# A change to a kernel

A Trainium2 kernel in raw Bass for eight cores. Each change is traced through the code before it is run; then its result is given, and at the end why.

## The inputs

The reference program's inputs, by name, type and shape, before any split over the cores:

~~~text
L0_attn_hidden_states: float32 [8, 2048, 2048]
L0_attn_Wq: float32 [2048, 2048]
L0_attn_Wk: float32 [2048, 2048]
L0_attn_Wv: float32 [2048, 2048]
L0_attn_Wb: float32 [2048, 2048]
L0_attn_Wo: float32 [2048, 2048]
L0_ffn_W_g: float32 [8192, 2048]
L0_ffn_W_u: float32 [8192, 2048]
L0_ffn_W_d: float32 [2048, 8192]
~~~

## The kernel

This version passes the check below. Parts that the changes do not touch are left out, as marked.

~~~python
import contextlib
import numpy as np
import concourse.bass as bass
import concourse.mybir as mybir
from concourse.bass_utils import run_bass_kernel_spmd
F32 = mybir.dt.float32
F16 = mybir.dt.float16
BF16 = mybir.dt.bfloat16
F8 = mybir.dt.float8e4
AF = mybir.ActivationFunctionType
ALU = mybir.AluOpType
AX = mybir.AxisListType
S = 2048
D = 2048
FH = 8192
LN_EPS = 1e-5
RMS_EPS = 1e-8
MAGIC = 12582912.0
PSCALE = 2.0 ** -18
STEPS = 32
BLOCKS = [b // 2 + 8 * (b % 2) for b in range(16)]
GROUPS = [(0, 0, 0), (0, 1, 0), (0, 0, 1), (0, 1, 1)]
GROUPS += [(hp, m, nt) for hp in range(1, 32) for m in (0, 1) for nt in (0, 1)]
LAST_GROUP = {2 * hp + m: g for g, (hp, m, nt) in enumerate(GROUPS)}
SIGNS = {0: [(1, q) for q in range(4)], 3: [(2, q) for q in range(4)]}
SIGNS.update({g: [(g // 2 + 1, 2 * (g % 2)), (g // 2 + 1, 2 * (g % 2) + 1)] for g in range(4, 126)})
QORDER = (2, 3, 0, 1)
SLOTS = {4 + 7 * k + i // 2: [(2 * k + (i + j) // 4, (i + j) % 4) for j in (0, 1)]
         for k in range(16) for i in (0, 2, 4, 6)}
OUTER_P = (0, 1, 5, 4, 6, 2, 3)
OUTER_W = (0, 2, 5, 4, 3, 1, 6)
OUTER_ADD = ((), ("u1",), ("u1",), ("u2",), ("v",), ("v", "u2"), ("u3",))
OUTER_TO = (("u1",), ("h11",), ("u2",), ("v",), (), ("h22", "u3"), ())
OUTER_END = {1: (0, 0), 4: (0, 1), 5: (1, 1), 6: (1, 0)}
ROWS = (4, 6)
INNER = (("a11", 0, False), ("a12", 4, False), ("s2", 0, True), ("a21", 0, True), ("s1", 4, False),
         ("a12", 0, False), ("a22", 4, False))
W_ORDER = (0, 4, 1, 2, 3)
TILES = ((0, 0), (1, 1), (0, 1), (1, 0))
RING = 12
def result_table():
    out, n_slot, n_x, stored, count = [], 0, 0, {}, [0] * 16
    loaded, user = [0] * 8, [None] * 8
    for o in range(7):
        for k in range(16):
            nt, dn = TILES[k // 4]
            i = 16 * o + k
            r = dict(o=o, k=k, nt=nt, dn=dn, j=k % 4, slots=[], adds=[], x=None, free=[])
            for _ in range(max(1, len(OUTER_TO[o]))):
                if o in ROWS and k >= 12:
                    slot = k
                else:
                    slot = n_slot % RING
                    n_slot += 1
                r["slots"].append(slot)
                r["free"].append(count[slot])
            for m, name in enumerate(OUTER_ADD[o]):
                u = (2 * k + m) % 8 if len(OUTER_ADD[o]) == 2 else k % 4
                loaded[u] += 1
                left = count[8 + u] if u >= 4 else 0
                r["adds"].append(dict(u=u, nth=loaded[u], user=user[u], left=left, name=name,
                                      stored=stored[name, nt, dn, k % 4]))
                user[u] = i
            if o in OUTER_END:
                r["x"] = n_x
                n_x += 1
            for name, slot in zip(OUTER_TO[o], r["slots"]):
                count[slot] += 1
                stored[name, nt, dn, k % 4] = (slot, count[slot])
            if o in ROWS:
                count[r["slots"][0]] += 1
            r["y"] = list(count)
            out.append(r)
    return out, stored
RESULTS, STORED = result_table()
def build():
    nc = bass.Bass("TRN2", target_bir_lowering=False)
    def dram(name, shape, dt, kind="Internal"):
        return nc.dram_tensor(name, shape, dt, kind=kind).ap()
    x_h = dram("x", [S, D], F32, "ExternalInput")
    xt_h = dram("xt", [4, 128, 16, 512], F32, "ExternalInput")
    wa_h = dram("wa", [8, 128, 16384], F32, "ExternalInput")
    wo_h = dram("wo", [128, 16, 2048], F32, "ExternalInput")
    wgu_h = dram("wgu", [64, 4, 128, 1024], F32, "ExternalInput")
    wd_h = dram("wd", [32, 4, 128, 1024], F32, "ExternalInput")
    cst_h = dram("cst", [128, 512], F32, "ExternalInput")
    y_h = dram("y", [S, D], F32, "ExternalOutput")
    so = dram("so", [16, 128, 16, 128], BF16)
    x1d = dram("x1d", [S, D], F32)
    pod = dram("pod", [7, 2, 128, 32, 512], F16)
    tbd = dram("tbd", [7, 7, 128, 16, 512], F8)
    acc = {n: dram(n, [2, 4, 128, 1024], F32) for n in ("u1", "u2", "u3", "v", "h11", "h22")}
    with contextlib.ExitStack() as stack:
        def sem(name):
            return stack.enter_context(nc.semaphore(name))
        def psum(name):
            return stack.enter_context(nc.psum_tensor(name, [128, 512], F32))
        def place(parts):
            out = {}
            with contextlib.ExitStack() as phase:
                for name, shape, dt in parts:
                    out[name] = phase.enter_context(nc.sbuf_tensor(name, shape, dt))
            return out
        pb = [psum(f"pb{i}") for i in range(8)]
        identf = stack.enter_context(nc.sbuf_tensor("identf", [128, 128], F32))
        onesf = stack.enter_context(nc.sbuf_tensor("onesf", [128, 128], F32))
        ident16 = stack.enter_context(nc.sbuf_tensor("ident16", [128, 128], F16))
        identb = stack.enter_context(nc.sbuf_tensor("identb", [128, 128], BF16))
        dq = stack.enter_context(nc.sbuf_tensor("dq", [128, 16], F32))
        cons = stack.enter_context(nc.sbuf_tensor("cons", [128, 4], F32))
        sm = stack.enter_context(nc.sbuf_tensor("sm", [128, 2, 40], F32))
        diag = stack.enter_context(nc.sbuf_tensor("diag", [128, 128], F32))
        mask = stack.enter_context(nc.sbuf_tensor("mask", [128, 256], F32))
        mv = stack.enter_context(nc.sbuf_tensor("mv", [128, 16, 2], F32))
        fin = stack.enter_context(nc.sbuf_tensor("fin", [128, 3, 16], F32))
        dsc = stack.enter_context(nc.sbuf_tensor("dsc", [128, 16], F32))
        eps_ln, eps_rms, magic = cons[:, 0:1], cons[:, 1:2], cons[:, 2:3]
        A = place([(f"x_fm{t}", [128, 16, 512], BF16) for t in range(4)]
                  + [(f"wset{i}", [128, 16384], BF16) for i in range(2)]
                  + [("qk", [128, 2, 2, 2, 512], BF16), ("k_tok", [128, 2, 4, 256], BF16),
                     ("u_tok", [128, 2, 4, 256], BF16), ("sig", [128, 2, 256], F32), ("att", [128, 2, 256], BF16),
                     ("state", [128, 2, 256], BF16), ("o_sb", [128, 2, 4, 256], BF16), ("wds", [128, 3, 1024], F32),
                     ("tb", [128, 4, 7, 1024], F8), ("ts", [128, 3, 7, 512], F8)])
        x_fm = [A[f"x_fm{t}"] for t in range(4)]
        wset = [A[f"wset{i}"] for i in range(2)]
        qk, k_tok, u_tok, sig, att = A["qk"], A["k_tok"], A["u_tok"], A["sig"], A["att"]
        state, o_sb, wds, tb, ts = A["state"], A["o_sb"], A["wds"], A["tb"], A["ts"]
        F = place([("_f0", [128, 16, 512], BF16), ("wqs", [128, 4096], F32), ("xs", [128, 16, 512], F32),
# ... lines 129 to 131 left out
        B = place([("wo_hi", [128, 8, 2048], BF16), ("xo0", [128, 4, 8, 512], F16), ("wo_lo", [128, 8, 2048], BF16),
# ... lines 133 to 139 left out
        C = place([("xt0", [128, 4, 8, 512], F16), ("_xo0", [128, 4, 8, 512], F16), ("xt1", [128, 2, 8, 512], F16),
# ... lines 141 to 145 left out
        def xop(nt, k):
            if k < 4:
                return xo[nt][:, k, :, :]
            if nt == 0:
                return C["xt0"][:, k - 4, :, :]
            return C["xt0"][:, 3, :, :] if k == 4 else C["xt1"][:, k - 5, :, :]
        E = place([("pa0", [128, 16, 512], F16), ("wb0", [128, 16, 512], F8), ("wb1", [128, 16, 512], F8),
# ... lines 153 to 160 left out
        L = place([("hrow", [128, 4, 1024], F32), ("_l1", [128, 2, 16, 512], F8), ("_l2", [128, 3, 16, 512], F16),
# ... lines 162 to 217 left out
        a_sum = sem("a_sum")
        pm = sem("pm")
        rc = sem("rc")
        cv = sem("cv")
        gm = sem("gm")
        sl = sem("sl")
        pv = sem("pv")
        p_out = [sem(f"p_out{i}") for i in range(2)]
        pa_in = [sem(f"pa_in{i}") for i in range(6)]
        wb_in = [sem(f"wb_in{i}") for i in range(5)]
        p31_in = [sem(f"p31_in{i}") for i in range(2)]
        s_sum = sem("s_sum")
        iv_mm = sem("iv_mm")
# ... lines 231 to 245 left out
        PLACE = []
        pl = dict(a11=0, a12=1, a21=2, a22=3, s1=4, s2=5)
        for _ in range(7):
            PLACE.append(pl)
            pl = dict(a11=pl["a11"], a12=pl["s2"], a21=pl["a21"], a22=pl["s1"], s1=pl["a12"], s2=pl["a22"])
        def p_place(o, name):
            return pa[PLACE[o][name]]
        def p_loaded(e, o, name):
            k = PLACE[o][name]
            n = sum(PLACE[i][a] == k for i in range(o + 1) for a in ("a11", "a12", "a21", "a22"))
            e.wait_ge(pa_in[k], 16 * n)
        def blk_of(r):
            return OUTER_END[r["o"]][0] * 8 + r["nt"] * 4 + r["j"]
        def result_place(slot):
            return ct[:, slot, :] if slot < RING else uld[:, slot - 8, :]
        def row_tiles(o, i):
            return [r for r in RESULTS[16 * o:16 * o + 16] if (r["nt"], r["j"]) == (i // 4, i % 4)]
        X_USE = [i for i, r in enumerate(RESULTS) if r["x"] is not None]
        def sync_program(e):
            e.dma_start(mask[:, :], cst_h[:, 0:256]).then_inc(cst_in, 16)
            e.dma_start(identf[:, :], cst_h[:, 256:384]).then_inc(cst_in, 16)
            for i in range(4):
                e.dma_start(xs[:, 4 * i:4 * i + 4, :], xt_h[0, :, 4 * i:4 * i + 4, :]).then_inc(xs_in[i], 16)
                e.dma_start(wqs[:, 1024 * i:1024 * (i + 1)], wa_h[0, :, 1024 * i:1024 * (i + 1)]).then_inc(wqs_in[i], 16)
            for i in range(2):
                e.dma_start(ks[:, 2048 * i:2048 * (i + 1)], wa_h[0, :, 4096 + 2048 * i:4096 + 2048 * (i + 1)]
                            ).then_inc(ks_in[i], 16)
            for i in range(4):
                e.dma_start(vbs[:, 2048 * i:2048 * (i + 1)], wa_h[0, :, 8192 + 2048 * i:8192 + 2048 * (i + 1)]
                            ).then_inc(vbs_in[i], 16)
            for i in range(4):
                e.wait_ge(x_cast, i + 1)
                e.dma_start(xs[:, 4 * i:4 * i + 4, :], xt_h[1, :, 4 * i:4 * i + 4, :]).then_inc(xs_in[i], 16)
            def load_wds(i):
                if i >= 128:
                    return
                if i >= 3:
                    e.wait_ge(wd_sgn, i - 2)
                e.dma_start(wds[:, i % 3, :], wd_h[i // 4, i % 4, :, :]).then_inc(wds_in[i % 3], 16)
            def store_so(s):
                hg, t = s // 4, s % 4
                e.wait_ge(o_ev, 4 * (s + 1))
                dst = so[t * 4:(t + 1) * 4, :, hg * 2:(hg + 1) * 2, :].transpose([1, 0, 2, 3]).rearrange(
                    "p c h j -> p c (h j)")
                e.dma_start(dst, o_sb[:, s % 2, :, :]).then_inc(so_out[s % 2], 16)
            def store_pair(k):
                e.wait_ge(wd_sum, 12 * (k + 1))
                i, j = (2 * k) % 4, (2 * k + 1) % 4
                for n, src, done in ((4, ts[:, 0, :, :], ts_out), (2, ts[:, 1, :, :], ts_out), (6, ts[:, 2, :, :], ts_out),
                                     (0, tb[:, i, :, 0:512], tb_out[i]), (3, tb[:, i, :, 512:1024], tb_out[i]),
                                     (1, tb[:, j, :, 0:512], tb_out[j]), (5, tb[:, j, :, 512:1024], tb_out[j])):
                    e.dma_start(tbd[:, n, :, k, :].transpose([1, 0, 2]), src).then_inc(done, 16)
            def load_ob(b):
                t = BLOCKS[b]
                if b == 0:
                    for i in range(4):
                        e.wait_ge(tb_out[i], 32 * 8)
                    e.wait_ge(ts_out, 48 * 16)
                if b >= 2:
                    e.wait_ge(wo_mm, 4 * (b - 1))
                s = 28 + t // 4
                e.wait_ge(so_out[s % 2], 16 * (s // 2 + 1))
                e.dma_start(ob[b % 2][:, :, :], so[t, :, :, :]).then_inc(ob_in[b % 2], 16)
            def load_xh(b):
                t = BLOCKS[b]
                if b >= 3:
                    e.wait_ge(x1_out[b % 3], 16 * (b // 3))
                    e.wait_ge(qf_made, b - 2)
                e.dma_start(xh[b % 3][:, :], x_h[t * 128:(t + 1) * 128, :]).then_inc(xh_in[b % 3], 16)
            def load_stg(i):
                u, q = i // 4, QORDER[i % 4]
                if i >= 2:
                    e.wait_ge(sgn, i - 1)
                e.dma_start(stg[:, i % 2, :], wgu_h[u, q, :, :]).then_inc(stg_in[i % 2], 16)
            n_in = 3
            for s in range(STEPS):
                if s == 0:
                    e.wait_ge(w_cast, 6)
                    for i in range(3):
                        load_wds(i)
                for slot in range(4):
                    q = 4 * s + slot
                    if slot == 3 and s > 0:
                        store_so(s - 1)
                    if q >= 13 and (q - 13) % 7 == 0 and (q - 13) // 7 < 16:
                        store_pair((q - 13) // 7)
                    for _ in SLOTS.get(q, ()):
                        load_wds(n_in)
                        n_in += 1
            load_ob(0)
            for b in range(3):
                load_xh(b)
            load_ob(1)
            store_so(31)
            e.wait_ge(so_out[1], 256)
            load_stg(0)
            load_stg(1)
            for b in range(16):
                if b + 2 < 16:
                    load_ob(b + 2)
                e.wait_ge(x1_made, b + 1)
                t = BLOCKS[b]
                e.dma_start(x1d[t * 128:(t + 1) * 128, :], xh[b % 3][:, :]).then_inc(x1_out[b % 3], 16)
                if b in (6, 7):
                    load_stg(b - 4)
                if b in (8, 9):
                    load_stg(b - 4)
                if b >= 1 and b + 2 < 16:
                    load_xh(b + 2)
            def store_p(n):
                e.wait_ge(pv, 4 * (n + 1))
                dst = pod[:, n % 2, :, n // 2, :].transpose([1, 0, 2])
                e.dma_start(dst, pp[:, n % 2, :, :]).then_inc(p_out[n % 2], 16)
            n_stg = 6
            for g in range(128):
                if g > 0 and GROUPS[g - 1][1] == 1 and g < 127:
                    store_p(2 * GROUPS[g - 1][0] + GROUPS[g - 1][2])
                for _ in SIGNS.get(g, ()):
                    if n_stg < 256:
                        load_stg(n_stg)
                        n_stg += 1
            def load_p(o, name, lo=0, hi=16):
                nt, kh = int(name[1]) - 1, int(name[2]) - 1
                k = PLACE[o][name]
                e.dma_start(pa[k][:, lo:hi, :], pod[OUTER_P[o], nt, :, kh * 16 + lo:kh * 16 + hi, :]
                            ).then_inc(pa_in[k], 16)
            def load_w(n):
                if n >= 49:
                    return
                k = W_ORDER[n % 5]
                e.dma_start(wb[k][:, :, :], tbd[OUTER_W[n // 7], n % 7, :, :, :]).then_inc(wb_in[k], 16)
            def load_tile(i):
                r = RESULTS[i]
                cols = slice(r["dn"] * 512, (r["dn"] + 1) * 512)
                for a in r["adds"]:
                    slot, count = a["stored"]
                    if a["user"] is not None:
                        e.wait_ge(f_made, a["user"] + 1)
                    if a["left"] > 0:
                        e.wait_ge(ct_out[8 + a["u"]], 16 * a["left"])
                    e.wait_ge(ct_out[slot], 16 * count)
                    e.dma_start(uld[:, a["u"], :], acc[a["name"]][r["nt"], r["j"], :, cols]
                                ).then_inc(uld_in[a["u"]], 16)
                if r["x"] is not None:
                    n = r["x"]
                    dh = OUTER_END[r["o"]][1]
                    row = blk_of(r) * 128
                    if n >= 4:
                        e.wait_ge(f_made, X_USE[n - 4] + 1)
                    e.dma_start(xld[:, n % 4, :], x1d[row:row + 128, dh * 1024 + r["dn"] * 512:
                                                      dh * 1024 + (r["dn"] + 1) * 512]).then_inc(xld_in[n % 4], 16)
            n_load = 0
            def load_to(end):
                nonlocal n_load
                while n_load < min(112, end):
                    load_tile(n_load)
                    n_load += 1
            def store_tile(i):
                r = RESULTS[i]
                cols = slice(r["dn"] * 512, (r["dn"] + 1) * 512)
                e.wait_ge(f_made, i + 1)
                for slot, name in zip(r["slots"], OUTER_TO[r["o"]]):
                    e.dma_start(acc[name][r["nt"], r["j"], :, cols], ct[:, slot, :]).then_inc(ct_out[slot], 16)
                load_to(82 if 78 <= i < 80 else i + 5)
            def store_y(o, i):
                th, dh = OUTER_END[o]
                row = slice(th * 1024 + i * 128, th * 1024 + (i + 1) * 128)
                e.wait_ge(y_made, (0 if o == 4 else 8) + i + 1)
                for r in row_tiles(o, i):
                    lo = dh * 1024 + r["dn"] * 512
                    slot = r["slots"][0]
                    e.dma_start(y_h[row, lo:lo + 512], result_place(slot)).then_inc(ct_out[slot], 16)
            e.wait_ge(gm, 128)
            load_w(1)
            e.wait_ge(pm, 7 * 127)
            for i in (0, 1):
                e.wait_ge(p_out[i], 16 * 31)
            load_p(0, "a11")
            load_w(0)
            load_p(0, "a12", 0, 15)
            load_p(0, "a21")
            store_p(62)
            e.wait_ge(pm, 7 * 128)
            load_p(0, "a22", 0, 15)
            for n in (2, 3, 4):
                load_w(n)
            e.wait_ge(p31_in[1], 16)
            for o in range(6):
                for k in range(7):
                    e.wait_ge(iv_mm, 28 * o + 4 * k + 4)
                    load_w(7 * o + k + 5)
                    if k == 0:
                        e.wait_ge(s_sum, 4 * o + 3)
                        load_p(o + 1, "a11")
                        if o == 5:
                            for i in range(4, 8):
                                store_y(4, i)
                            load_to(84)
                    elif k == 1:
                        for i in range(4):
                            store_tile(16 * o + i)
                    elif k == 2:
                        e.wait_ge(s_sum, 4 * o + 4)
                        load_p(o + 1, "a12")
                    elif k == 3:
                        load_p(o + 1, "a21")
                    elif k == 4:
                        load_p(o + 1, "a22")
                        for i in range(4, 8):
                            store_tile(16 * o + i)
                    else:
                        for i in range(4 * k - 12, 4 * k - 8):
                            store_tile(16 * o + i)
                        if o == 4 and k == 6:
                            for i in range(4):
                                store_y(4, i)
            e.wait_ge(iv_mm, 28 * 6 + 4)
            load_w(47)
            for k in range(4):
                store_tile(96 + k)
            e.wait_ge(iv_mm, 28 * 6 + 8)
            load_w(48)
            for k in range(4, 8):
                store_tile(96 + k)
            for i in range(4):
                store_tile(96 + 8 + i)
                store_y(6, i)
            for i in range(4):
                store_y(6, 4 + i)
            for i in range(2):
                e.wait_ge(hr_out[i], 64)
            e.wait_ge(hl_out, 128)
            for i in range(16):
                e.wait_ge(ct_out[i], 16 * RESULTS[-1]["y"][i])
        def scalar_program(e):
            n_st = 0
            def wd_sign(unit, q):
                n = 4 * unit + q
                e.wait_ge(wds_in[n % 3], 16 * (n // 3 + 1))
                if unit >= 4:
                    e.wait_ge(tb_out[unit % 4], 32 * (unit // 4))
                e.activation(tb[:, unit % 4, q, :], wds[:, n % 3, :], AF.Sign, saturate=False).then_inc(wd_sgn, 1)
            def copy_state(s, c):
                nonlocal n_st
                if s < 0 or (s % 4) * 4 + c == 15:
                    return
                e.wait_ge(st_mm, n_st + 1)
                e.activation(state[:, n_st % 2, :], pb[7][:, 0:256], AF.Copy).then_inc(st_ev, 1)
                n_st += 1
            for i in range(4):
                cols = slice(1024 * i, 1024 * (i + 1))
                e.wait_ge(wqs_in[i], 16)
                e.activation(wset[0][:, cols], wqs[:, cols], AF.Copy).then_inc(w_cast, 1)
            for i in range(2):
                e.wait_ge(ks_in[i], 16)
                e.activation(wset[0][:, 4096 + 2048 * i:4096 + 2048 * (i + 1)], ks[:, 2048 * i:2048 * (i + 1)], AF.Copy
                             ).then_inc(w_cast, 1)
            e.wait_ge(ready, 1)
            for s in range(STEPS):
                def signs(slot):
                    for unit, q in SLOTS.get(4 * s + slot, ()):
                        wd_sign(unit, q)
                def k_copy(h):
                    e.wait_ge(pa_mm, 8 * s + 3 + h)
                    e.activation(qk[:, s % 2, 1, h, :], pb[(2 + h) % 4][:, :], AF.Copy).then_inc(k_ev, 1)
                def sigmoid(j):
                    e.wait_ge(pa_mm, 8 * s + 5 + j)
                    if s * 4 + j >= 2:
                        e.wait_ge(u_ev, s * 4 + j - 1)
                    e.activation(sig[:, j % 2, :], pb[j][:, 256:512], AF.Sigmoid).then_inc(sig_ev, 1)
                copy_state(s - 1, 0)
                signs(0)
                k_copy(0)
                copy_state(s - 1, 1)
                signs(1)
                k_copy(1)
                copy_state(s - 1, 2)
                signs(2)
                sigmoid(0)
                copy_state(s - 1, 3)
                sigmoid(1)
                signs(3)
                e.wait_ge(kt_mm, s + 1)
                e.activation(k_tok[:, s % 2, :, :].rearrange("p a b -> p (a b)"), pb[4][:, :].bitcast(BF16), AF.Copy
                             ).then_inc(kt_ev, 1)
                sigmoid(2)
                sigmoid(3)
            def evict_tr(b, banks):
                t = BLOCKS[b]
                th, nt, jj = t // 8, t % 8 // 4, t % 4
                for kh in range(2):
                    e.wait_ge(tr_mm, 2 * b + kh + 1)
                    e.activation(xo[nt][:, kh * 2 + th, :, jj * 128:(jj + 1) * 128],
                                 pb[banks[kh]][:, :].bitcast(F16).rearrange("p (k j) -> p k j", k=8), AF.Copy
                                 ).then_inc(tr_ev, 1)
                e.wait_ge(db_mm, b + 1)
                e.activation(d_bc[:, th, nt, jj * 128:(jj + 1) * 128], pb[banks[2]][:, 0:128], AF.Copy
                             ).then_inc(db_ev, 1)
            def make_qf(b):
                e.wait_ge(q_scale, b + 1)
                if b > 0:
                    e.wait_ge(xq_made, b)
                e.activation(qf[:, :], xh[b % 3][:, :], AF.Identity, bias=magic, scale=sm[:, b % 2, 35:36]
                             ).then_inc(qf_made, 1)
            def normalize(b):
                m = sm[:, b % 2, :]
                e.wait_ge(ln_var, b + 1)
                e.activation(m[:, 29:30], m[:, 25:26], AF.Sqrt, bias=eps_ln).then_inc(ln_sd, 1)
                e.wait_ge(ln_inv, b + 1)
                e.activation(m[:, 31:32], m[:, 30:31], AF.Sqrt, bias=eps_rms).then_inc(rv_sd, 1)
                e.activation(xh[b % 3][:, :], xh[b % 3][:, :], AF.Identity, bias=m[:, 28:29], scale=m[:, 27:28]
                             ).then_inc(x1_made, 1)
            def sign_weights(u, i):
                n = 4 * u + i
                e.wait_ge(stg_in[n % 2], 16 * (n // 2 + 1))
                if u == 1:
                    e.wait_ge(wo_mm, 64)
                if u >= 2:
                    e.wait_ge(pm, 7 * (LAST_GROUP[u - 2] + 1))
                e.activation(ao[u % 2][:, QORDER[i], :], stg[:, n % 2, :], AF.Sign).then_inc(sgn, 1)
            for b in range(16):
                if b == 0:
                    copy_state(31, 0)
                    copy_state(31, 1)
                    copy_state(31, 2)
                if b >= 2:
                    evict_tr(b - 2, (4, 5, 6))
                if b >= 1:
                    make_qf(b - 1)
                if b == 5:
                    e.wait_ge(so_out[0], 256)
                    sign_weights(0, 0)
                    sign_weights(0, 1)
                if b == 9:
                    sign_weights(0, 2)
                    sign_weights(0, 3)
                normalize(b)
            n_gate = 0
            def copy_r(g, i):
                m = GROUPS[g][1]
                n = 3 * g + i
                e.wait_ge(pm, 7 * g + (1, 3, 5)[i])
                if n >= 4:
                    e.wait_ge(cv, 5 * ((n - 4) // 3) + (1, 2, 4)[(n - 4) % 3])
                e.activation(rr[:, n % 4, :], pb[4 * (g % 2)][:, :], AF.Copy, scale=PSCALE if m else 1.0
                             ).then_inc(rc, 1)
            def silu_pair(g, th):
                nonlocal n_gate
                hp, m, nt = GROUPS[g]
                e.wait_ge(gm, 2 * n_gate + th + 1)
                if hp > 0:
                    e.wait_ge(pv, 4 * (2 * (hp - 1) + nt + 1))
                e.activation(ss[:, nt, th, :, :], cc[:, th, :, :], AF.Silu).then_inc(sl, 1)
                if th == 1:
                    n_gate += 1
            for g in range(128):
                todo = list(SIGNS.get(g, ()))
                copy_r(g, 0)
                if g > 0 and GROUPS[g - 1][1] == 0:
                    if g == 1:
                        e.wait_ge(x1_out[2], 80)
                    silu_pair(g - 1, 0)
                    silu_pair(g - 1, 1)
                copy_r(g, 1)
                if g == 0:
                    evict_tr(14, (4, 5, 6))
                half = (len(todo) + 1) // 2
                for u, i in todo[:half]:
                    sign_weights(u, i)
                if g == 0:
                    make_qf(15)
                if g == 1:
                    evict_tr(15, (0, 1, 2))
                copy_r(g, 2)
                for u, i in todo[half:]:
                    sign_weights(u, i)
            def deviation(first, last, step):
                e.wait_ge(st_var, step)
                e.activation(fin[:, 0, first:last], mv[:, first:last, 1], AF.Sqrt, bias=eps_ln).then_inc(st_sd, 1)
            def block_y(o, i, step):
                n = OUTER_END[o][0] * 8 + i
                e.wait_ge(st_inv, step)
                for r in row_tiles(o, i):
                    t = result_place(r["slots"][0])
                    y = e.activation(t, t, AF.Identity, bias=fin[:, 2, n:n + 1], scale=fin[:, 1, n:n + 1])
                y.then_inc(y_made, 1)
            e.wait_ge(pv, 256)
            e.dma_start(pod[:, 1, :, 31, :].transpose([1, 0, 2]), pp[:, 1, :, :]).then_inc(p_out[1], 16)
            for i in (0, 1):
                e.wait_ge(p_out[i], 16 * 32)
            for nt, name in enumerate(("a12", "a22")):
                e.dma_start(p_place(0, name)[:, 15, :], pod[0, nt, :, 31, :]).then_inc(p31_in[nt], 16)
            for o in range(7):
                for j in range(4):
                    e.wait_ge(iv_mm, 28 * o + j + 1)
                    if o > 0:
                        e.wait_ge(c_ev, 20 * (o - 1) + 16 + j + 1)
                    e.activation(r13[:, j, :], pb[j][:, :], AF.Copy).then_inc(r_ev, 1)
                for j in range(4):
                    e.wait_ge(iv_mm, 28 * o + 8 + j + 1)
                    if o > 0:
                        e.wait_ge(c_ev, 20 * (o - 1) + 12 + j + 1)
                    e.activation(r2[:, j, :], pb[j][:, :], AF.Copy).then_inc(r_ev, 1)
                for j in range(4):
                    e.wait_ge(iv_mm, 28 * o + 12 + j + 1)
                    e.wait_ge(c_ev, 20 * o + j + 1)
                    e.activation(r13[:, j, :], pb[j][:, :], AF.Copy).then_inc(r_ev, 1)
                if o == 4:
                    for h in range(2):
                        deviation(4 * h, 4 * h + 4, h + 1)
                        for i in range(4 * h, 4 * h + 4):
                            block_y(4, i, h + 1)
            for i in range(8):
                deviation(8 + i, 9 + i, 3 + i)
                if i > 0:
                    block_y(6, i - 1, 2 + i)
            block_y(6, 7, 10)
        def tensor_program(e):
            n_st = 0
            def scan_a(s, c):
                if s < 0:
                    return
                n = 4 * s + c
                if c == 0:
                    e.wait_ge(q_ev, 2 * (s + 1))
                    e.wait_ge(k_ev, 2 * (s + 1))
                if n >= 1:
                    e.wait_ge(masked, n)
                for h in range(2):
                    cols = slice(c * 128, (c + 1) * 128)
                    lo = (n % 2) * 256 + h * 128
                    mm = e.matmul(pb[5][:, lo:lo + 128], qk[:, s % 2, 1, h, cols], qk[:, s % 2, 0, h, cols],
                                  start=True, stop=True, skip_group_check=True)
                mm.then_inc(a_mm, 1)
            def scan_b(s, c):
                nonlocal n_st
                if s < 0:
                    return
                n = 4 * s + c
                g = (s % 4) * 4 + c
                if c == 0:
                    e.wait_ge(u_ev, 4 * (s + 1))
                    e.wait_ge(kt_ev, s + 1)
                e.wait_ge(masked, n + 1)
                if n >= 1:
                    e.wait_ge(o_ev, n)
                if n_st > 0:
                    e.wait_ge(st_ev, n_st)
                for h in range(2):
                    lo = (n % 2) * 256 + h * 128
                    u_l = u_tok[:, s % 2, c, h * 128:(h + 1) * 128]
                    mm = e.matmul(pb[6][:, lo:lo + 128], u_l, att[:, n % 2, h * 128:(h + 1) * 128],
                                  start=True, stop=g == 0, skip_group_check=True)
                    if g > 0:
                        mm = e.matmul(pb[6][:, lo:lo + 128], state[:, (n_st - 1) % 2, h * 128:(h + 1) * 128],
                                      qk[:, s % 2, 0, h, c * 128:(c + 1) * 128],
                                      start=False, stop=True, skip_group_check=True)
                mm.then_inc(o_mm, 1)
                if g < 15:
                    for h in range(2):
                        mm = e.matmul(pb[7][:, h * 128:(h + 1) * 128], k_tok[:, s % 2, c, h * 128:(h + 1) * 128],
                                      u_tok[:, s % 2, c, h * 128:(h + 1) * 128], start=g == 0 and h == 0,
                                      stop=g == 14 and h == 1, skip_group_check=True)
                    mm.then_inc(st_mm, 1)
                    n_st += 1
            e.wait_ge(ready, 1)
            for s in range(STEPS):
                hg, t = s // 4, s % 4
                w = wset[hg % 2]
                def project(i):
                    if i < 4:
                        if s > 0:
                            e.wait_ge(u_ev, 4 * (s - 1) + i + 1)
                    elif i < 6:
                        e.wait_ge(q_ev, 2 * s + i - 3)
                    else:
                        e.wait_ge(k_ev, 2 * s + i - 5)
                    if t == 0 and hg > 0 and i == 0:
                        e.wait_ge(q_in[hg % 2], 64 * (hg // 2 + hg % 2))
                    if t == 0 and hg > 0 and i == 2:
                        e.wait_ge(k_in[hg % 2], 64 * (hg // 2 + hg % 2))
                    if t == 0 and hg > 0 and i == 4:
                        e.wait_ge(vb_in[hg % 2], 128 * (hg // 2 + hg % 2))
                    if hg == 0 and t > 1 and i == 0:
                        e.wait_ge(x_in[t], 16)
                    for kt in range(16):
                        if s == 0 and i == 0 and kt % 4 == 0:
                            e.wait_ge(x_cast, kt // 4 + 1)
                            e.wait_ge(w_cast, kt // 4 + 1)
                        if s == 0 and i == 2 and kt % 8 == 0:
                            e.wait_ge(w_cast, 5 + kt // 8)
                        if s == 0 and i == 4 and kt % 4 == 0:
# ... lines 738 to 814 left out
            products = ((0, 0, 0, True), (1, 1, 2, True), (0, 5, 5, False), (2, 4, 4, True), (0, 2, 1, False),
                        (3, 3, 6, True), (1, 6, 3, True))
            for g, (hp, m, nt) in enumerate(GROUPS):
                u = 2 * hp + m
                first = hp == 0 and m == 0
                for k, (bank, wk, xk, start) in enumerate(products):
                    if k == 0:
                        if g == 0:
# ... lines 823 to 855 left out
                    for kt in range(8):
                        mm = e.matmul(pb[4 * (g % 2) + bank][:, :], ao[u % 2][:, wk, kt * 128:(kt + 1) * 128],
                                      x[:, kt, :], start=start and kt == 0, stop=kt == 7, skip_group_check=True)
                    mm.then_inc(pm, 1)
                    if g == 0 and k == 2:
                        turn(14, (4, 5, 6))
# ... lines 862 to 865 left out
            for o in range(7):
                for n, (name, bank, more) in enumerate(INNER):
                    k = W_ORDER[(7 * o + n) % 5]
                    pblk, wblk = p_place(o, name), wb[k]
                    e.wait_ge(wb_in[k], 16 * ((7 * o + n) // 5 + 1))
                    if n == 0:
                        p_loaded(e, o, "a11")
                    elif n == 1:
                        p_loaded(e, o, "a12")
                        if o == 0:
                            e.wait_ge(p31_in[0], 16)
                    elif n == 2:
                        e.wait_ge(s_sum, 4 * o + 2)
# ... lines 879 to 908 left out
        def vector_program(e):
# ... lines 910 to 916 left out
            def scan_mask(s, c):
                if s < 0:
                    return
                n = 4 * s + c
                lo = (n % 2) * 256
                e.wait_ge(a_mm, n + 1)
                e.tensor_tensor(att[:, n % 2, :], pb[5][:, lo:lo + 256], mask[:, :], op=ALU.mult).then_inc(masked, 1)
            def scan_out(s, c):
                if s < 0:
                    return
                n = 4 * s + c
                lo = (n % 2) * 256
                e.wait_ge(o_mm, n + 1)
                if c == 0 and s >= 2:
                    e.wait_ge(so_out[s % 2], 16 * (s // 2))
                e.tensor_copy(o_sb[:, s % 2, c, :], pb[6][:, lo:lo + 256]).then_inc(o_ev, 1)
            def cast_x(t, i):
                e.wait_ge(xs_in[i], 16 * (t + 1))
                if t == 1:
                    e.wait_ge(w_cast, 4)
                e.tensor_copy(x_fm[t][:, 4 * i:4 * i + 4, :], xs[:, 4 * i:4 * i + 4, :]).then_inc(x_cast, 1)
# ... lines 938 to 940 left out
                def q_copy(h):
                    e.wait_ge(pa_mm, 8 * s + 1 + h)
                    e.tensor_copy(qk[:, s % 2, 0, h, :], pb[h][:, :]).then_inc(q_ev, 1)
                def gate_v(j):
                    e.wait_ge(sig_ev, 4 * s + j + 1)
                    e.tensor_tensor(u_tok[:, s % 2, j, :], pb[j][:, 0:256], sig[:, j % 2, :], op=ALU.mult
                                    ).then_inc(u_ev, 1)
# ... lines 948 to 969 left out
            def add_x(b, i):
                m = sm[:, b % 2, :]
                cols = slice(i * 512, (i + 1) * 512)
                e.wait_ge(wo_mm, 4 * b + i + 1)
                e.tensor_tensor(xh[b % 3][:, cols], xh[b % 3][:, cols], pb[i][:, :], op=ALU.add).then_inc(wo_add, 1)
                e.drain()
                e.bn_stats(m[:, i * 6:(i + 1) * 6], xh[b % 3][:, cols])
            def stats(b):
                m = sm[:, b % 2, :]
                e.drain()
                e.bn_aggr(m[:, 24:26], m[:, 0:24]).then_inc(ln_var, 1)
                e.wait_ge(ln_sd, b + 1)
                e.reciprocal(m[:, 27:28], m[:, 29:30])
                e.drain()
                e.scalar_tensor_tensor(m[:, 28:29], m[:, 24:25], -1.0, m[:, 27:28], op0=ALU.mult, op1=ALU.mult)
                e.scalar_tensor_tensor(m[:, 30:31], m[:, 25:26], m[:, 27:28], m[:, 27:28], op0=ALU.mult,
                                       op1=ALU.mult).then_inc(ln_inv, 1)
            def scales(b):
                m = sm[:, b % 2, :]
                e.wait_ge(x1_made, b + 1)
                e.wait_ge(rv_sd, b + 1)
                e.tensor_reduce(m[:, 33:34], xh[b % 3][:, :], axis=AX.X, op=ALU.max, apply_absolute_value=True)
                e.reciprocal(m[:, 32:33], m[:, 31:32])
                e.drain()
                e.reciprocal(m[:, 34:35], m[:, 33:34])
                e.tensor_scalar(dq[:, BLOCKS[b]:BLOCKS[b] + 1], m[:, 33:34], 1.0 / 127.0, m[:, 32:33], op0=ALU.mult,
                                op1=ALU.mult)
                e.drain()
                e.tensor_scalar_mul(m[:, 35:36], m[:, 34:35], 127.0).then_inc(q_scale, 1)
            def quantize(b):
                e.wait_ge(qf_made, b + 1)
                if b > 0:
                    e.wait_ge(tr_mm, 2 * b)
                    e.wait_ge(db_mm, b)
                e.tensor_scalar(diag[:, :], identf[:, :], dq[:, BLOCKS[b]:BLOCKS[b] + 1], None, op0=ALU.mult)
                e.tensor_scalar(xq[:, :], qf[:, :], MAGIC, None, op0=ALU.subtract).then_inc(xq_made, 1)
# ... lines 1006 to 1020 left out
            def t_sum(nt, k, a, b, dst, op):
                e.tensor_tensor(xop(nt, dst)[:, 0:5, :], xop(nt, a)[:, 0:5, :], xop(nt, b)[:, 0:5, :], op=op
                                ).then_inc(t_dve, 1)
                e.drain()
# ... lines 1025 to 1032 left out
            for g, (hp, m, nt) in enumerate(GROUPS):
                X, Y, V, Z = (pb[4 * (g % 2) + i] for i in range(4))
                sc = PSCALE if m else 1.0
                def r(i):
                    return rr[:, (3 * g + i) % 4, :]
                e.wait_ge(pm, 7 * g + 2)
                e.wait_ge(rc, 3 * g + 1)
                if n_gate > 0:
# ... lines 1041 to 1044 left out
                if g == 0:
                    quantize(15)
                e.wait_ge(pm, 7 * g + 4)
                e.wait_ge(rc, 3 * g + 2)
                e.scalar_tensor_tensor(cc[:, 1, 0, :], V[:, :], sc, r(1), op0=ALU.mult, op1=ALU.add).then_inc(cv, 1)
                e.wait_ge(rc, 3 * g + 3)
                e.scalar_tensor_tensor(cc[:, 1, 1, :], V[:, :], sc, r(2), op0=ALU.mult, op1=ALU.add).then_inc(cv, 1)
                if g == 1:
# ... lines 1053 to 1056 left out
                    t_sum(1, 3, 5, 2, 6, ALU.subtract)
                e.wait_ge(pm, 7 * g + 6)
                e.scalar_tensor_tensor(cc[:, 0, 1, :], Z[:, :], -sc, r(2), op0=ALU.mult, op1=ALU.add).then_inc(cv, 1)
                e.wait_ge(pm, 7 * g + 7)
                e.drain()
                e.scalar_tensor_tensor(cc[:, 1, 0, :], Y[:, :], sc, cc[:, 1, 0, :], op0=ALU.mult, op1=ALU.add
# ... lines 1063 to 1071 left out
                else:
                    p = pp[:, n_up % 2, :, :]
                    if n_up >= 2:
                        e.wait_ge(p_out[n_up % 2], 16 * (n_up // 2))
                    if n_up == 0:
                        e.wait_ge(x1_out[0], 96)
# ... lines 1078 to 1087 left out
            def p_sum(o, dst, a, b, op):
                e.tensor_tensor(p_place(o, dst)[:, :, :], p_place(o, a)[:, :, :], p_place(o, b)[:, :, :], op=op
                                ).then_inc(s_sum, 1)
                e.drain()
            def s1(o):
                p_loaded(e, o, "a21")
                p_loaded(e, o, "a22")
                if o == 0:
                    e.tensor_tensor(p_place(0, "s1")[:, 0:15, :], p_place(0, "a21")[:, 0:15, :],
                                    p_place(0, "a22")[:, 0:15, :], op=ALU.add)
                    e.wait_ge(p31_in[1], 16)
                    e.tensor_tensor(p_place(0, "s1")[:, 15, :], p_place(0, "a21")[:, 15, :],
                                    p_place(0, "a22")[:, 15, :], op=ALU.add).then_inc(s_sum, 1)
                    e.drain()
                else:
                    e.wait_ge(iv_mm, 28 * (o - 1) + 24)
                    p_sum(o, "s1", "a21", "a22", ALU.add)
            def s2(o):
                p_loaded(e, o, "a11")
                if o > 0:
                    e.wait_ge(iv_mm, 28 * o)
                p_sum(o, "s2", "s1", "a11", ALU.subtract)
            def s3(o):
                p_sum(o, "a21", "a11", "a21", ALU.subtract)
            def s4(o):
                e.wait_ge(iv_mm, 28 * o + 8)
                p_sum(o, "a12", "a12", "s2", ALU.subtract)
            def result(i):
                r = RESULTS[i]
# ... lines 1117 to 1160 left out
            def aggregate(first, last):
                e.drain()
                for n in range(first, last):
                    mm = e.bn_aggr(mv[:, n, :], bst[:, n, :])
                mm.then_inc(st_var, 1)
            def scale_rows(first, last, step):
                e.wait_ge(st_sd, step)
                e.reciprocal(fin[:, 1, first:last], fin[:, 0, first:last])
                e.drain()
                e.scalar_tensor_tensor(fin[:, 2, first:last], mv[:, first:last, 0], -1.0, fin[:, 1, first:last],
                                       op0=ALU.mult, op1=ALU.mult).then_inc(st_inv, 1)
            e.tensor_scalar_mul(dsc[:, :], dq[:, :], 2.0 ** 18)
            e.wait_ge(pm, 7 * 128)
            s1(0)
            s2(0)
            for i in (0, 1):
                e.wait_ge(p_out[i], 16 * 32)
            for o in range(7):
                s3(o)
# ... lines 1180 to 1206 left out
            def load_piece(n):
                hg, i = 1 + n // 16, n % 16
                done = (q_in, k_in, vb_in, vb_in)[i // 4][hg % 2]
                if hg >= 2:
                    e.wait_ge(pa_mm, 32 * (hg - 1))
                e.dma_start(wset[hg % 2][:, 1024 * i:1024 * (i + 1)], wa_h[hg, :, 1024 * i:1024 * (i + 1)]
                            ).then_inc(done, 16)
            n_piece = 0
            def next_piece(q):
                nonlocal n_piece
                if n_piece < 112 and q >= 16 * (n_piece // 16):
                    load_piece(n_piece)
                    n_piece += 1
            def load_x(t):
                e.dma_start(x_fm[t][:, :, :], xt_h[t, :, :, :]).then_inc(x_in[t], 16)
# ... lines 1222 to 1278 left out
            def unit_sums(u):
                a = ao[u % 2]
                e.wait_ge(sgn, 4 * u + 2)
                e.tensor_tensor(a[:, 4, :], a[:, 2, :], a[:, 3, :], op=ALU.add).then_inc(a_sum, 1)
                e.wait_ge(sgn, 4 * u + 3)
                e.wait_ge(a_sum, 4 * u + 1)
                e.tensor_tensor(a[:, 5, :], a[:, 4, :], a[:, 0, :], op=ALU.subtract).then_inc(a_sum, 1)
                e.tensor_tensor(a[:, 2, :], a[:, 0, :], a[:, 2, :], op=ALU.subtract).then_inc(a_sum, 1)
                e.wait_ge(sgn, 4 * u + 4)
                e.wait_ge(a_sum, 4 * u + 2)
                e.tensor_tensor(a[:, 6, :], a[:, 1, :], a[:, 5, :], op=ALU.subtract).then_inc(a_sum, 1)
            def t_sums(nt):
                def half(k):
                    return xop(nt, k)[:, 5:8, :]
                e.tensor_tensor(half(4), half(1), half(0), op=ALU.subtract).then_inc(t_pool, 1)
                e.wait_ge(t_pool, 4 * nt + 1)
                e.tensor_tensor(half(5), half(3), half(4), op=ALU.subtract).then_inc(t_pool, 1)
                e.tensor_tensor(half(1), half(3), half(1), op=ALU.subtract).then_inc(t_pool, 1)
                e.wait_ge(t_pool, 4 * nt + 2)
                e.tensor_tensor(half(6), half(5), half(2), op=ALU.subtract).then_inc(t_pool, 1)
# ... lines 1299 to 1307 left out
            def load_h11(k):
                if k >= 2:
                    e.wait_ge(hr_out[k % 2], 32)
                e.dma_start(hrow[:, 2 * (k % 2):2 * (k % 2) + 2, :],
                            acc["h11"][k // 2, 2 * (k % 2):2 * (k % 2) + 2, :, :].transpose([1, 0, 2])
                            ).then_inc(hr_in[k % 2], 16)
            def norm_h11(k):
                e.wait_ge(hr_in[k % 2], 16 * (k // 2 + 1))
                for i in (2 * k, 2 * k + 1):
                    row = hrow[:, i % 4, :]
                    e.tensor_scalar(row, row, fin[:, 1, i:i + 1], fin[:, 2, i:i + 1], op0=ALU.mult, op1=ALU.add
                                    ).then_inc(half_made, 1)
                    e.wait_ge(half_made, i + 1)
                    e.dma_start(y_h[i * 128:(i + 1) * 128, 0:1024], row).then_inc(hr_out[k % 2], 16)
            def load_h22(k):
                e.dma_start(hl[:, 2 * k:2 * k + 2, :],
                            acc["h22"][k // 2, 2 * (k % 2):2 * (k % 2) + 2, :, :].transpose([1, 0, 2])
                            ).then_inc(hl_in[k], 16)
            def norm_h22(i):
                n = 8 + i
                e.wait_ge(hl_in[i // 2], 16)
                e.wait_ge(st_inv, 3 + i)
                e.tensor_scalar(hl[:, i, :], hl[:, i, :], fin[:, 1, n:n + 1], fin[:, 2, n:n + 1],
                                op0=ALU.mult, op1=ALU.add).then_inc(half_made, 1)
                e.wait_ge(half_made, 8 + i + 1)
                e.dma_start(y_h[n * 128:(n + 1) * 128, 1024:2048], hl[:, i, :]).then_inc(hl_out, 16)
# ... lines 1334 to 1359 left out
            def _(e):
                sync_program(e)
            @block.scalar
            def _(e):
                scalar_program(e)
            @block.tensor
            def _(e):
                tensor_program(e)
            @block.vector
            def _(e):
                vector_program(e)
            @block.gpsimd
            def _(e):
                gpsimd_program(e)
    return nc
def kernel(L0_attn_hidden_states, L0_attn_Wq, L0_attn_Wk, L0_attn_Wv,
# ... lines 1376 to 1379 left out
    def heads(w):
        return w.reshape(16, 128, 8, 256).transpose(2, 1, 0, 3)
    wa = np.concatenate([heads(wq).reshape(8, 128, 4096), heads(wk).reshape(8, 128, 4096),
                         np.concatenate([heads(wv), heads(wb)], axis=3).reshape(8, 128, 8192)], axis=2)
    def quarters(w):
        t = np.asarray(w, dtype=np.float32).reshape(2, 32, 128, 2, 8, 128)
        return t.transpose(1, 0, 3, 5, 4, 2).reshape(32, 4, 128, 1024)
# ... lines 1387 to 1390 left out
    cst[:, 0:256] = np.tile(np.triu(np.ones((128, 128), dtype=np.float32)), (1, 2))
# ... lines 1392 to 1396 left out
    for b in range(8):
        m = {"x": np.ascontiguousarray(x[b]),
             "xt": np.ascontiguousarray(x[b].reshape(4, 512, 16, 128).transpose(0, 3, 2, 1))}
        m.update(shared)
        in_maps.append(m)
    res = run_bass_kernel_spmd(nc, in_maps, core_ids=list(range(8)))
    return np.stack([r["y"] for r in res.results], axis=0)
~~~

## The check

Each version is built for the chip and then run in the instruction-level simulator with its race detector on. The run must end, and the outputs must be finite and agree with the reference within bounds. A version can fail by a data race, a semaphore race, a deadlock, NaN or inf, wrong values, a read of memory that it has not written, or a refusal by the build. The simulator fills memory that was never written with NaN and refuses most reads of bytes that still belong to an earlier tile. The race detector takes semaphore waits and drains, with what follows from them, as order. Queue order serves between TensorE's matmuls and transposes, except in the row-tile case below; on another engine it does not order a compute instruction's write after an earlier compute instruction's read, whatever the distance. It also counts as data races, when nothing orders them, two engines on one PSUM bank and 32-partition quadrant, reads included; two matmuls from different row tiles of one tiling mode into one bank and quadrant; and two Pool instructions in which different Q7 cores both read or both write the same 16 partitions, the cores being counted from each operand's start partition. A wait on an engine's compute instruction covers its earlier compute instructions. Most reads of SBUF or PSUM bytes last written under another tensor's name are refused, padding included.

## Change 1, to the kernel above

~~~diff
--- before.py
+++ after.py
@@ -20,10 +20,12 @@
 STEPS = 32
 BLOCKS = [b // 2 + 8 * (b % 2) for b in range(16)]
 GROUPS = [(0, 0, 0), (0, 1, 0), (0, 0, 1), (0, 1, 1)]
-GROUPS += [(hp, m, nt) for hp in range(1, 32) for m in (0, 1) for nt in (0, 1)]
+GROUPS += [(hp, m, nt) for hp in range(1, 31) for m in (0, 1) for nt in (0, 1)]
+GROUPS += [(31, 0, 0), (31, 1, 0), (31, 0, 1), (31, 1, 1)]
 LAST_GROUP = {2 * hp + m: g for g, (hp, m, nt) in enumerate(GROUPS)}
 SIGNS = {0: [(1, q) for q in range(4)], 3: [(2, q) for q in range(4)]}
-SIGNS.update({g: [(g // 2 + 1, 2 * (g % 2)), (g // 2 + 1, 2 * (g % 2) + 1)] for g in range(4, 126)})
+SIGNS.update({g: [(g // 2 + 1, 2 * (g % 2)), (g // 2 + 1, 2 * (g % 2) + 1)] for g in range(4, 124)})
+SIGNS[124] = [(63, q) for q in range(4)]
 QORDER = (2, 3, 0, 1)
 SLOTS = {4 + 7 * k + i // 2: [(2 * k + (i + j) // 4, (i + j) % 4) for j in (0, 1)]
          for k in range(16) for i in (0, 2, 4, 6)}
@@ -356,14 +358,6 @@
                 e.wait_ge(pv, 4 * (n + 1))
                 dst = pod[:, n % 2, :, n // 2, :].transpose([1, 0, 2])
                 e.dma_start(dst, pp[:, n % 2, :, :]).then_inc(p_out[n % 2], 16)
-            n_stg = 6
-            for g in range(128):
-                if g > 0 and GROUPS[g - 1][1] == 1 and g < 127:
-                    store_p(2 * GROUPS[g - 1][0] + GROUPS[g - 1][2])
-                for _ in SIGNS.get(g, ()):
-                    if n_stg < 256:
-                        load_stg(n_stg)
-                        n_stg += 1
             def load_p(o, name, lo=0, hi=16):
                 nt, kh = int(name[1]) - 1, int(name[2]) - 1
                 k = PLACE[o][name]
@@ -374,6 +368,20 @@
                     return
                 k = W_ORDER[n % 5]
                 e.dma_start(wb[k][:, :, :], tbd[OUTER_W[n // 7], n % 7, :, :, :]).then_inc(wb_in[k], 16)
+            n_stg = 6
+            for g in range(128):
+                if g == 126:
+                    e.wait_ge(pm, 7 * 126)
+                    e.wait_ge(p_out[0], 16 * 31)
+                    load_p(0, "a11")
+                    load_w(0)
+                    load_p(0, "a12", 0, 15)
+                if g > 0 and GROUPS[g - 1][1] == 1:
+                    store_p(2 * GROUPS[g - 1][0] + GROUPS[g - 1][2])
+                for _ in SIGNS.get(g, ()):
+                    if n_stg < 256:
+                        load_stg(n_stg)
+                        n_stg += 1
             def load_tile(i):
                 r = RESULTS[i]
                 cols = slice(r["dn"] * 512, (r["dn"] + 1) * 512)
@@ -415,20 +423,18 @@
                     lo = dh * 1024 + r["dn"] * 512
                     slot = r["slots"][0]
                     e.dma_start(y_h[row, lo:lo + 512], result_place(slot)).then_inc(ct_out[slot], 16)
+            e.wait_ge(p_out[1], 16 * 31)
+            load_p(0, "a21")
+            e.wait_ge(p_out[0], 16 * 32)
+            e.dma_start(p_place(0, "a12")[:, 15, :], pod[0, 0, :, 31, :]).then_inc(p31_in[0], 16)
             e.wait_ge(gm, 128)
             load_w(1)
-            e.wait_ge(pm, 7 * 127)
-            for i in (0, 1):
-                e.wait_ge(p_out[i], 16 * 31)
-            load_p(0, "a11")
-            load_w(0)
-            load_p(0, "a12", 0, 15)
-            load_p(0, "a21")
-            store_p(62)
+            load_w(2)
             e.wait_ge(pm, 7 * 128)
             load_p(0, "a22", 0, 15)
-            for n in (2, 3, 4):
+            for n in (3, 4):
                 load_w(n)
+            e.wait_ge(p31_in[0], 16)
             e.wait_ge(p31_in[1], 16)
             for o in range(6):
                 for k in range(7):
@@ -631,10 +637,8 @@
                 y.then_inc(y_made, 1)
             e.wait_ge(pv, 256)
             e.dma_start(pod[:, 1, :, 31, :].transpose([1, 0, 2]), pp[:, 1, :, :]).then_inc(p_out[1], 16)
-            for i in (0, 1):
-                e.wait_ge(p_out[i], 16 * 32)
-            for nt, name in enumerate(("a12", "a22")):
-                e.dma_start(p_place(0, name)[:, 15, :], pod[0, nt, :, 31, :]).then_inc(p31_in[nt], 16)
+            e.wait_ge(p_out[1], 16 * 32)
+            e.dma_start(p_place(0, "a22")[:, 15, :], pod[0, 1, :, 31, :]).then_inc(p31_in[1], 16)
             for o in range(7):
                 for j in range(4):
                     e.wait_ge(iv_mm, 28 * o + j + 1)
~~~

### Trace

1. The hunks, in order.
 - Tables: the groups of hp 31 become (31,0,0), (31,1,0), (31,0,1), (31,1,1) at indices 124 to 127. `SIGNS[124]` takes all four quarters of unit 63, and entry 125 goes.
 - Sync: the `n_stg` loop moves below `load_w`. At g = 126 it gains a wait on `pm` 7*126 and one on `p_out[0]` 16*31, then loads of "a11", W piece 0 and rows 0 to 14 of "a12". The `g < 127` condition on `store_p` goes.
 - Sync tail: "a21" follows `p_out[1]` 16*31. Row 15 of "a12" is now loaded here into `p31_in[0]`, after `p_out[0]` 16*32. `load_w(2)` moves ahead of the `pm` 7*128 wait. The wait on `pm` 7*127 goes, and a wait on `p31_in[0]` is added.
 - Scalar: only row 15 of "a22" stays there, after `p_out[1]` 16*32.

2. Do the signs of unit 63 still arrive in time? Group 125 now uses `u` = 63. `sign_weights(63, i)` waits `pm` >= 7*(`LAST_GROUP[61]`+1) = 7*124 = 868, since unit 61 last runs in group 123. Scalar reaches these calls in g = 124 after `copy_r(124,1)`, which needs `pm` 871. Group 124 reads unit 62 in `ao[0]`, while unit 63 goes to `ao[1]`. That overwrite is safe, and nothing in it waits on group 125.

3. Could the `stg` loads and those four signs wait on each other? Before g = 124 the loader has issued 6 + 8 + 240 = 254 pieces, numbers 0 to 253. At g = 124 it issues 254, which waits `sgn` 253 (sign 252 done), and 255, which waits `sgn` 254 (sign 253 done). Signs 252 and 253 need pieces already issued. The chain advances, and the cap of 256 stops the remaining two trips.
 The `store_p(61)` ahead of these loads waits `pv` 248, which comes from group 123 on Vector. Its gate is group 121, whose SiLU is in scalar trip 122. No cycle appears.

4. Are the `store_p` indices and counts right? g = 126 looks at `GROUPS[125]` = (31,1,0), giving `store_p(62)` with `pv` >= 252. g = 127 looks at `GROUPS[126]` = (31,0,1), where m is 0, so nothing is stored. Piece 63 stays on Scalar after `pv` 256. `p_out[0]` receives n = 0, 2, ..., 62, which is 32 increments of 16; `p_out[1]` receives 31 from sync and one from Scalar. The removed `g < 127` condition therefore costs nothing.

5. Are the early P reads of `pod` backed by finished writes? "a11" reads rows 0 to 15 of nt 0, and "a12" with `lo=0, hi=15` reads 16 to 30. `p_out[0]` >= 16*31 covers n = 0 to 60, rows 0 to 30. Row 31 is read after 16*32. "a21" reads rows 0 to 15 of nt 1 after `p_out[1]` 16*31. Each wait is for every increment issued on that semaphore so far, so no partial count can satisfy it.

6. Do the early loads at g = 126 land on live operands? `place` frees its tensors on return, so the C and E sets start at one base as far as the printed lines show. C begins with `xt0`, [128, 4, 8, 512] F16, 8192 bytes per slice: bytes 0 to 32767. `xop` gives slices 0 to 2 to nt 0 (k = 4 to 6), and `C["xt0"][:, 3, :, :] if k == 4` gives slice 3 to nt 1.
 E begins with `pa0` at 0 to 16383, `wb0` at 16384 to 24575 and `wb1` at 24576 to 32767. So `pa0` and `wb0` cover only nt 0 operands. The last nt 0 group is now 125, and `pm` 7*126 = 882 marks its end. These two loads are ordered. The place of `pa[1]` is in left-out layout lines, so nothing is decided about it here.

7. What does `load_w(2)` write? `W_ORDER[2]` is 1, so it writes `wb[1]`, which is `wb1`, bytes 24576 to 32767. By step 6 that is exactly `xt0[:, 3]`, the operand `xop(1, 4)`. Before the change it came after `e.wait_ge(pm, 7 * 128)`, the end of the last nt 1 group.

8. Who still reads `xop(1, 4)`? Group 127 is (31,1,1), with nt 1. The product `(2, 4, 4, True)` is k = 3, has `xk` = 4, and its eight matmuls read that slice. Its completion takes `pm` to 7*127+4 = 893.

9. Does a wait ahead of `load_w(2)` imply `pm` 893? The sync waits before it are `pm` 882, `p_out[0]` 16*31, `pv` 252, `p_out[1]` 16*31, `p_out[0]` 16*32 and `gm` 128. The stores behind those `p_out` counts reach n = 61 and n = 62, hence group 125 at the latest. `gm` 128 belongs to the gate of group 126, (31,0,1).
 Could the left-out Vector lines put that last gate after product 3 of group 127? Scalar in g = 127 runs `copy_r(127,0)`, then `silu_pair(126, ...)`, which waits `gm` up to 2*63+2 = 128, and only then `copy_r(127,1)`. Vector in g = 127 waits `pm` 7*g+4 and directly after it `rc` 3*g+2, which needs `copy_r(127,1)`. Apart from `quantize(15)`, which runs at g = 0 only, nothing is printed between the two waits, so `gm` 128 must have come before Vector's `pm` 893 wait. No printed wait orders the DMA after the read.

10. Could queue order help? The write is a DMA issued from sync and the read is on TensorE; the Trainium skill's overview says engines are independent and meet only through semaphores. Nothing later makes group 127 wait for `wb_in[1]` either, so the pair is unordered in both directions. On either timing, the DMA write to `wb1` and the matmul read of `xt0[:, 3]` are an unordered access to the same SBUF bytes.

11. The rest, briefly. `load_w(1)` still follows `gm` 128. "a22" and pieces 3 and 4 still follow `pm` 7*128. TensorE waits `p31_in[0]` before "a12", and Vector waits `p31_in[1]` before row 15 of "a22" in `s1(0)`. Vector's `p_out` waits of 16*32 before `s3` remain. These show no second fault.

12. Weighing: the reordering of groups, signs and P loads holds wherever its lines are printed. The moved `load_w(2)` lost the `pm` 7*128 wait that protected the nt 1 operand in the same bytes. That conflict exists on every schedule. If the write happens to land first, wrong values or a refused read could follow, but the unordered pair is the primary fault, so a data race is the expected first report.

Verdict before the run: it fails with a data race (chance of passing: 5 in 100).

### Result

The version failed with a data race.

~~~text
RaceCondition: Single-core race (core 0)
WRITE(wb1) without proper synchronization with prior op READ(xt0) which is PE instruction #13777, but this WRITE is only synchronized with PE instructions through #13752. The current op is SDMA packets on HWDGE queue of SP (qSPDynamicHW) engines 0,1,2,3,4,5,6,7,8,9,10,11,12,13,14,15 (#665 on engine 0).
Prior Instruction I-22379 :  PE Matmult out=[dt.float32@pb6_set:[[512, 128], [1, 512]]] in=[dt.float16@xt0_set+12288:[[16384, 128], [1, 512]], dt.bfloat16@ao1_set+4096:[[7168, 128], [1, 128]]] start_tensor_calc=True stop_tensor_calc=False tile_size=(128, 128) tile_position=(0, 0) 
Current Instruction I-1289 :  SP DMACopy out=[dt.float8e4@wb1_set:[[8192, 128], [1, 8192]]] in=[dt.float8e4@tbd_set+2097152:[[8192, 128], [1, 8192]]] queue=qSPDynamicHW mode=Copy oob_is_err=True cce_op=AluOpType.bypass single_packet=False ant_dge_precooked=True  update:S[wb_in1]+=16
~~~

## Trying a fix

Steps 7 to 9 found this: SP DMA I-1289 writes `wb1` while PE matmul I-22379 reads `xt0` slice 3. Piece 2 needs `pm` 7*127+4, still ahead of 7*128. Scalar also lost `p_out[0]` 16*32 before `r13`, whose place is left out; that wait returns too.

~~~diff
--- before.py
+++ after.py
@@ -430,4 +430,5 @@
             e.wait_ge(gm, 128)
             load_w(1)
+            e.wait_ge(pm, 7 * 127 + 4)
             load_w(2)
             e.wait_ge(pm, 7 * 128)
@@ -638,5 +639,6 @@
             e.wait_ge(pv, 256)
             e.dma_start(pod[:, 1, :, 31, :].transpose([1, 0, 2]), pp[:, 1, :, :]).then_inc(p_out[1], 16)
-            e.wait_ge(p_out[1], 16 * 32)
+            for i in (0, 1):
+                e.wait_ge(p_out[i], 16 * 32)
             e.dma_start(p_place(0, "a22")[:, 15, :], pod[0, 1, :, 31, :]).then_inc(p31_in[1], 16)
             for o in range(7):
~~~

Count 893 comes from the last matmul that reads `xop(1, 4)`; the later products of group 127 take `xk` 1, 6 and 3. The write of `wb1` then follows every read of those bytes. Neither wait can deadlock, since neither product 3 nor store 62 depends on piece 2 or on row 15 of "a22". The remaining risk is a second conflict in left-out layout lines, hidden behind the first report; the loads issued earlier had raised none by then. Chance of passing: 85 in 100.

The patched version passed the check.

The run confirms that `pm` 7*127+4 orders piece 2 behind the last read of those bytes; the patched version was not run on a chip. The patch cures the fault and keeps `load_w(2)` ahead of the `pm` 7*128 wait. A place behind that wait would also do, with more order. The wait on `p_out[0]` restored in Scalar rests on left-out layout lines, undoes a deletion of the change, and was not tested alone.

## Why change 1 failed

The rule comes from the printed code: a load into bytes that an earlier phase's tensor shares must wait for the last product that reads them. Before the change, `e.wait_ge(pm, 7 * 128)` protected this write, as it counts the last product of group 127. The Trainium skill's overview calls unsynchronised concurrent access by independent engines a real hazard, so a chip could overwrite the operand before it is read (not run).

The trace in hindsight. Steps 7 to 9 decided it: the overlap of `wb1` with `xt0[:, 3]`, the reader in group 127, and the missing wait.

Step 5 is false in "Each wait is for every increment issued on that semaphore so far": Scalar's store of piece 63 also increments `p_out[1]` and may already be issued. Vector's wait on `p_out[n_up % 2]` for `16 * (n_up // 2)`, 496 at `n_up` = 63, closes that.

Step 9 is false in "Apart from `quantize(15)`": that call stands before the `pm` wait, and the two waits are adjacent. Its ordering of `gm` 128 also assumed, from left-out lines, that Vector increments `gm`.

Step 6's common base rested on printed lines, and the report on this pair supports it. The run of the patched version showed no second fault.

To carry over. When a load moves ahead of a wait in a kernel whose phases share SBUF, convert the destination to bytes, find the old tensor's last reader there, and check that the remaining waits cover that last read.
